# A change to a kernel

A Trainium2 kernel in Tile. Each change is traced through the code before it is run; then its result is given, and at the end why.

## The inputs

From the reference program:

~~~python
kernel_name = 'mk_gnn_ffn_d4_gnn_r16_d9afd5'
~~~

The reference program's inputs, by name, type and shape:

~~~text
x: float32 [625, 512]
src: int32 [20000]
dst: int32 [20000]
edge_type_32: int32 [20000]
edge_weight: float32 [20000]
edge_weight1: float32 [20000, 1]
L0_gnn_weight: float32 [8, 512, 512]
L0_gnn_bias: float32 [512]
L0_ffn_Wg: float32 [512, 16]
L0_ffn_bg: float32 [16]
L0_ffn_We: float32 [16, 512, 512]
L0_ffn_be: float32 [16, 512]
L1_gnn_W_conv: float32 [512, 128]
L1_gnn_b_conv: float32 [128]
L1_gnn_W_lin: float32 [128, 512]
L1_gnn_b_lin: float32 [512]
L1_ffn_gate_weight: float32 [1, 512, 8]
L1_ffn_experts: float32 [8, 512, 512]
L2_gnn_bases: float32 [8, 512, 512]
L2_gnn_w_comp: float32 [32, 8]
L2_gnn_h_bias: float32 [512]
L2_ffn_W_ih: float32 [4, 2048, 512]
L2_ffn_W_hh: float32 [4, 2048, 512]
L2_ffn_b_ih: float32 [4, 2048]
L2_ffn_b_hh: float32 [4, 2048]
L2_ffn_W_sel: float32 [4, 1536]
L2_ffn_b_sel: float32 [4]
L3_gnn_W1: float32 [512, 1024]
L3_gnn_att_src1: float32 [4, 256]
L3_gnn_att_dst1: float32 [4, 256]
L3_gnn_b1: float32 [1024]
L3_gnn_W2: float32 [1024, 1024]
L3_gnn_att_src2: float32 [4, 256]
L3_gnn_att_dst2: float32 [4, 256]
L3_gnn_b2: float32 [1024]
L3_gnn_fcW: float32 [1024, 512]
L3_gnn_fcb: float32 [512]
L3_ffn_r_w1: float32 [512, 128]
L3_ffn_r_b1: float32 [128]
L3_ffn_r_w2: float32 [128, 3]
L3_ffn_r_b2: float32 [3]
L3_ffn_wq0: float32 [512, 512]
L3_ffn_wk0: float32 [512, 512]
L3_ffn_wv0: float32 [512, 512]
L3_ffn_wo0: float32 [512, 512]
L3_ffn_wq1: float32 [512, 512]
L3_ffn_wk1: float32 [512, 256]
L3_ffn_wv1: float32 [512, 256]
L3_ffn_wo1: float32 [512, 512]
L3_ffn_wq2: float32 [512, 512]
L3_ffn_wk2: float32 [512, 64]
L3_ffn_wv2: float32 [512, 64]
L3_ffn_wo2: float32 [512, 512]
~~~

## The kernel

This version passes the check below. Parts that the changes do not touch are left out, as marked.

~~~python
from contextlib import ExitStack
import concourse.bass as bass
import concourse.tile as tile
from concourse import mybir
from concourse._compat import with_exitstack
from concourse.masks import make_identity
F32 = mybir.dt.float32
F16 = mybir.dt.float16
BF16 = mybir.dt.bfloat16
I32 = mybir.dt.int32
U32 = mybir.dt.uint32
AF = mybir.ActivationFunctionType
ALU = mybir.AluOpType
AX = mybir.AxisListType
PSUM = bass.MemoryType.PSUM
DRAM = bass.MemoryType.DRAM
N = 625
D = 512
E = 20000
P = 125
NT = N // P
DC = D // 128
EC = E // P
SPLIT = ((0, 512), (512, N))
class _Kernel:
    def __init__(self, tc, a, out):
        self.tc, self.nc, self.a, self.out = tc, tc.nc, a, out
    def row_bcast(self, ap, n, parts=P):
        return bass.AP(tensor=ap.tensor, offset=ap.offset, ap=[[0, parts], [1, n]])
    def layer_norm(self, pool):
        nc, x = self.nc, self.x
        st = pool.tile([P, NT, 6], F32, name="ln_st")
        mv = pool.tile([P, NT, 2], F32, name="ln_mv")
        rs = pool.tile([P, NT], F32, name="ln_rs")
        xn = pool.tile([P, NT, D], F32, name="ln_x")
# ... lines 36 to 46 left out
    def transpose_nodes(self, src, dst, psum):
        nc = self.nc
        for t in range(NT):
            ps = psum.tile([128, DC, P], F32, name="tr_ps")
            for c in range(DC):
                nc.tensor.transpose(ps[:, c, :], src[:, t, c * 128 : (c + 1) * 128], self.ident[:P, :P])
            nc.vector.tensor_copy(dst[:, :, t * P : (t + 1) * P], ps)
    def setup(self, ctx):
        tc, nc, a = self.tc, self.nc, self.a
        const = self.const = ctx.enter_context(tc.tile_pool(name="const", bufs=1))
        self.dram = ctx.enter_context(tc.tile_pool(name="dram", bufs=1, space=DRAM))
        self.x = const.tile([P, NT, D], F32, name="x")
        nc.sync.dma_start(self.x, a["x"].rearrange("(t p) c -> p t c", p=P))
        self.ident = const.tile([128, 128], F32, name="ident")
        make_identity(nc, self.ident)
        self.eps = const.tile([P, 1], F32, name="eps")
        nc.vector.memset(self.eps, 1e-5)
        self.ones = const.tile([128, 128], F32, name="ones")
        nc.vector.memset(self.ones, 1.0)
        self.iota = const.tile([P, N], F16, name="iota")
        nc.gpsimd.iota(self.iota, pattern=[[1, N]], base=0, channel_multiplier=0,
                       allow_small_or_imprecise_dtypes=True)
        self.node = const.tile([P, NT], F32, name="node")
# ... lines 70 to 72 left out
    def graph(self):
        tc, nc, a, const = self.tc, self.nc, self.a, self.const
        def edges(name, key, dtype):
            e = const.tile([P, EC], dtype, name=name)
            nc.sync.dma_start(e, a[key].rearrange("(p c) -> p c", p=P))
            return e
# ... lines 79 to 83 left out
        self.src = const.tile([P, EC], F32, name="src_f")
        self.dst = const.tile([P, EC], F32, name="dst_f")
        nc.vector.tensor_copy(self.src, self.src_i)
        nc.vector.tensor_copy(self.dst, dst_i)
        self.count = const.tile([P, NT, N], F32, name="count")
        self.deg_w = const.tile([P, NT], F32, name="deg_w")
        with tc.tile_pool(name="graph", bufs=1) as pool, tc.tile_pool(
            name="onehot", bufs=4
        ) as oh, tc.tile_pool(name="graph_ps", bufs=1, space=PSUM) as psum:
            w3 = pool.tile([P, EC, 3], BF16, name="w3")
            rest = pool.tile([P, EC], F32, name="w_rest")
# ... lines 95 to 99 left out
            R = N - 512
            main = [psum.tile([P, 512], F32, name=f"cnt{t}") for t in range(NT)]
            side = [psum.tile([P, 512], F32, name=f"cnt_side{i}") for i in range(2)]
# ... lines 103 to 106 left out
            for c in range(EC):
                s1 = oh.tile([P, N], BF16, name="src_1h")
                d1 = oh.tile([P, N], BF16, name="dst_1h")
# ... lines 110 to 123 left out
    def gather_sum(self, table, width, index, weight, finish):
        tc, nc = self.tc, self.nc
        with tc.tile_pool(name="gather", bufs=6) as gp, tc.tile_pool(
            name="wonehot", bufs=4
        ) as oh, tc.tile_pool(name="gather_ps", bufs=1, space=PSUM) as psum:
            acc = [psum.tile([P, 512], F32, name=f"acc{t}") for t in range(NT)]
            for c in range(EC):
                m = gp.tile([P, width], F32, name="msg")
                nc.gpsimd.indirect_dma_start(
                    out=m, out_offset=None, in_=table,
                    in_offset=bass.IndirectOffsetOnAxis(ap=index[:, c : c + 1], axis=0),
                )
                w1 = oh.tile([P, N], F32, name="dst_w")
                nc.vector.tensor_scalar(w1, self.iota, self.dst[:, c : c + 1], weight[:, c : c + 1],
                                        op0=ALU.is_equal, op1=ALU.mult)
                for t in range(NT):
                    nc.tensor.matmul(acc[t][:, :width], w1[:, t * P : (t + 1) * P], m,
                                     start=c == 0, stop=c == EC - 1)
            for t in range(NT):
                finish(t, acc[t][:, :width])
    def bias_row(self, pool, key, name="bias"):
        b = pool.tile([P, D], F32, name=name)
        self.nc.sync.dma_start(b, self.row_bcast(self.a[key], D))
        return b
    def inv_sqrt(self, pool, deg, name):
        nc = self.nc
        shape = list(deg.shape)
        r = pool.tile(shape, F32, name=name)
        pos = pool.tile(shape, F32, name=name + "_pos")
        nc.vector.tensor_scalar(r, deg, 1e-30, None, op0=ALU.max)
        nc.scalar.activation(r, r, AF.Sqrt)
        nc.vector.reciprocal(r, r)
        nc.vector.tensor_scalar(pos, deg, 0.0, None, op0=ALU.is_gt)
        nc.vector.tensor_mul(r, r, pos)
        return r
    def store(self):
        self.nc.sync.dma_start(self.out.rearrange("(t p) c -> p t c", p=P), self.x)
    def l0_gnn(self):
        tc, nc, a, x = self.tc, self.nc, self.a, self.x
        K = 8
        with ExitStack() as ctx:
            pool = ctx.enter_context(tc.tile_pool(name="ch", bufs=1))
            wp = ctx.enter_context(tc.tile_pool(name="ch_w", bufs=2))
            tp = ctx.enter_context(tc.tile_pool(name="ch_t", bufs=3))
            xn = self.layer_norm(pool)
            bias = self.bias_row(pool, "L0_gnn_bias")
            lap = pool.tile([P, NT, N], F32, name="lap")
            with tc.tile_pool(name="ch_deg", bufs=1) as dp, tc.tile_pool(
                name="ch_deg_ps", bufs=1, space=PSUM
            ) as psum:
                col = psum.tile([P, NT], F32, name="deg_col")
                row = psum.tile([P, 1024], F32, name="deg_row")
# ... lines 176 to 191 left out
            psum = ctx.enter_context(tc.tile_pool(name="ch_ps", bufs=1, space=PSUM))
            acc = [psum.tile([P, D], F32, name=f"ch_acc{t}") for t in range(NT)]
            prev, cur = None, xn
            for k in range(K):
                w = wp.tile([128, DC, D], F32, name="ch_wk")
                nc.sync.dma_start(w, a["L0_gnn_weight"][k].rearrange("(c p) o -> p c o", p=128))
                if k:
                    nxt = tp.tile([P, NT, D], F32, name="ch_x")
                    for t in range(NT):
                        ps = psum.tile([P, D], F32, name="ch_l", bufs=2)
# ... lines 202 to 211 left out
                xT = wp.tile([128, DC, N], F32, name="ch_xT")
                for t in range(NT):
                    ps = psum.tile([128, DC, P], F32, name="ch_tr")
# ... lines 215 to 225 left out
    def l0_ffn(self):
        tc, nc, a, x = self.tc, self.nc, self.a, self.x
        NE = 16
        with tc.tile_pool(name="sw", bufs=1) as pool, tc.tile_pool(
            name="sw_ps", bufs=2, space=PSUM
        ) as psum, tc.tile_pool(name="sw_ps1", bufs=1, space=PSUM) as ps1:
            wg = pool.tile([128, DC, NE], F32, name="wg")
            nc.sync.dma_start(wg, a["L0_ffn_Wg"].rearrange("(c p) e -> p c e", p=128))
            bg = pool.tile([1, NE], F32, name="bg")
            nc.sync.dma_start(bg, a["L0_ffn_bg"].rearrange("(o e) -> o e", o=1))
            xn = self.layer_norm(pool)
            mean = pool.tile([128, DC], F32, name="mean")
            pm = ps1.tile([128, DC], F32, name="mean_ps")
# ... lines 239 to 243 left out
            pl = ps1.tile([1, NE], F32, name="gate_ps")
            for c in range(DC):
                nc.tensor.matmul(pl, mean[:, c : c + 1], wg[:, c, :], start=c == 0, stop=c == DC - 1)
            sc = pool.tile([1, NE], F32, name="scores")
            st = pool.tile([1, 4], F32, name="sm")
# ... lines 249 to 253 left out
            mx = pool.tile([1, 8], F32, name="mx")
            ix = pool.tile([1, 8], U32, name="ix")
            nc.vector.max_with_indices(mx, ix, sc)
            e = nc.sync.value_load(ix[0:1, 0:1], min_val=0, max_val=NE - 1)
            w = pool.tile([128, DC, D], F32, name="we")
# ... lines 259 to 261 left out
            b = pool.tile([1, D], F32, name="be")
            nc.sync.dma_start(b, a["L0_ffn_be"][bass.ds(e, 1), :])
            pg = ps1.tile([P, 1], F32, name="gate_col")
            nc.tensor.matmul(pg, self.ones[:1, :P], mx[:, 0:1], start=True, stop=True)
            gate = pool.tile([P, 1], F32, name="gate")
            nc.vector.tensor_copy(gate, pg)
            xT = pool.tile([128, DC, N], F32, name="xT")
            self.transpose_nodes(xn, xT, psum)
            for t in range(NT):
                ps = psum.tile([P, D], F32, name="y_ps")
# ... lines 272 to 277 left out
    def l1_gnn(self):
        tc, nc, a, x = self.tc, self.nc, self.a, self.x
        H = 128
        with tc.tile_pool(name="gc", bufs=1) as pool:
            wc = pool.tile([128, DC, H], F32, name="wc")
            nc.sync.dma_start(wc, a["L1_gnn_W_conv"].rearrange("(c p) h -> p c h", p=128))
            wl = pool.tile([H, D], F32, name="wl")
            nc.sync.dma_start(wl, a["L1_gnn_W_lin"])
            bc = pool.tile([P, H], F32, name="bc")
            nc.sync.dma_start(bc, self.row_bcast(a["L1_gnn_b_conv"], H))
            bias = self.bias_row(pool, "L1_gnn_b_lin")
            table = self.dram.tile([N, H], F32, name="conv_table")
            xn = self.layer_norm(pool)
            deg = pool.tile([P, NT], F32, name="deg")
            nc.vector.tensor_scalar_add(deg, self.deg_w, 1.0)
            dinv = self.inv_sqrt(pool, deg, "dinv")
            h = pool.tile([P, NT, H], F32, name="h")
            agg = pool.tile([P, NT, H], F32, name="agg")
            with tc.tile_pool(name="gc_ps", bufs=2, space=PSUM) as psum:
                xT = pool.tile([128, DC, N], F32, name="xT")
                self.transpose_nodes(xn, xT, psum)
                for t in range(NT):
                    ps = psum.tile([P, H], F32, name="h_ps")
# ... lines 301 to 304 left out
            nc.sync.dma_start(table.rearrange("(t p) h -> p t h", p=P), h)
            def finish(t, ps):
                nc.vector.tensor_add(agg[:, t, :], ps, h[:, t, :])
                nc.vector.scalar_tensor_tensor(agg[:, t, :], agg[:, t, :], dinv[:, t : t + 1], bc,
                                               op0=ALU.mult, op1=ALU.add)
            self.gather_sum(table, H, self.src_i, self.ew, finish)
            with tc.tile_pool(name="gc_ps2", bufs=2, space=PSUM) as psum, tc.tile_pool(
                name="gc2", bufs=2
            ) as p2:
                for t in range(NT):
                    pt = psum.tile([H, P], F32, name="aggT_ps")
                    nc.tensor.transpose(pt, agg[:, t, :], self.ident[:P, :P])
                    aT = p2.tile([H, P], F32, name="aggT")
                    nc.scalar.copy(aT, pt)
                    ps = psum.tile([P, D], F32, name="lin_ps")
# ... lines 320 to 322 left out
    def l1_ffn(self):
        tc, nc, a, x = self.tc, self.nc, self.a, self.x
        NE, ITERS = 8, 8
        M = N // NE
        with ExitStack() as ctx:
            pool = ctx.enter_context(tc.tile_pool(name="ec", bufs=1))
            p2 = ctx.enter_context(tc.tile_pool(name="ec2", bufs=2))
            psum = ctx.enter_context(tc.tile_pool(name="ec_ps", bufs=2, space=PSUM))
            gw = pool.tile([128, DC, NE], F32, name="gw")
            nc.sync.dma_start(gw, a["L1_ffn_gate_weight"].rearrange("h (c p) e -> p (h c) e", p=128))
            xn = self.layer_norm(pool)
            xT = pool.tile([128, DC, N], F32, name="xT")
            self.transpose_nodes(xn, xT, psum)
            g = pool.tile([P, NT, NE], F32, name="gates")
            for t in range(NT):
                ps = psum.tile([P, NE], F32, name="small_ps")
# ... lines 339 to 342 left out
            for _ in range(ITERS):
                ps = psum.tile([P, NE], F32, name="small_ps")
                for t in range(NT):
                    nc.tensor.matmul(ps, self.ones[:P, :P], g[:, t, :], start=t == 0, stop=t == NT - 1)
                rc = p2.tile([P, NE], F32, name="rc")
                nc.vector.reciprocal(rc, ps)
                nc.vector.tensor_mul(g, g, rc[:, None, :].to_broadcast([P, NT, NE]))
                rr = p2.tile([P, NT], F32, name="rr")
# ... lines 351 to 353 left out
            before = pool.tile([P, NT, N], BF16, name="before")
# ... lines 355 to 357 left out
            gt = pool.tile([P, NT, NE], F32, name="greater")
            eq = pool.tile([P, NT, NE], F32, name="equal")
            scratch = pool.tile([P, N], BF16, name="scratch")
            for e in range(NE):
                pr = psum.tile([P, 1024], F32, name="row_ps", bufs=1)
# ... lines 363 to 366 left out
                row = p2.tile([P, N], F32, name="row")
# ... lines 368 to 376 left out
            sel = pool.tile([P, NT, NE], F32, name="sel")
            nc.vector.tensor_scalar(sel, gt, float(M), None, op0=ALU.is_lt)
            free = pool.tile([P, NT, NE], F32, name="free")
# ... lines 380 to 384 left out
            for e in range(NE):
                w = p2.tile([128, DC, D], F32, name="expert")
                nc.sync.dma_start(w, a["L1_ffn_experts"][e].rearrange("(c p) o -> p c o", p=128))
                for t in range(NT):
                    ps = psum.tile([P, D], F32, name="y_ps")
# ... lines 390 to 392 left out
                    nc.vector.scalar_tensor_tensor(x[:, t, :], ps, sel[:, t, e : e + 1], x[:, t, :],
                                                   op0=ALU.mult, op1=ALU.add)
    def l2_gnn(self):
        tc, nc, a, x = self.tc, self.nc, self.a, self.x
        R, NB = 32, 8
        table = self.dram.tile([R * N, D], F32, name="rel_table")
        with tc.tile_pool(name="rg", bufs=1) as pool, tc.tile_pool(name="rg2", bufs=2) as p2:
            bases = pool.tile([128, NB, DC, D], F32, name="bases")
            for b in range(NB):
                nc.sync.dma_start(bases[:, b], a["L2_gnn_bases"][b].rearrange("(c p) o -> p c o", p=128))
            wc = pool.tile([128, R, NB], F32, name="w_comp")
# ... lines 404 to 407 left out
            with tc.tile_pool(name="rg_ps", bufs=2, space=PSUM) as psum:
                xn = self.layer_norm(pool)
                xT = pool.tile([128, DC, N], F32, name="xT")
                self.transpose_nodes(xn, xT, psum)
                for r in range(R):
                    w = p2.tile([128, DC, D], F32, name="w_rel")
                    nc.scalar.activation(w, bases[:, 0], AF.Copy, scale=wc[:, r, 0:1])
                    wf = w.rearrange("p c o -> p (c o)")
                    for b in range(1, NB):
                        nc.vector.scalar_tensor_tensor(
                            wf, bases[:, b].rearrange("p c o -> p (c o)"), wc[:, r, b : b + 1], wf,
                            op0=ALU.mult, op1=ALU.add,
                        )
                    h = p2.tile([P, NT, D], F32, name="h_rel")
                    for t in range(NT):
                        ps = psum.tile([P, D], F32, name="h_ps")
                        for c in range(DC):
                            nc.tensor.matmul(ps, xT[:, c, t * P : (t + 1) * P], w[:, c, :],
                                             start=c == 0, stop=c == DC - 1)
                        nc.scalar.copy(h[:, t, :], ps)
                    nc.sync.dma_start(
                        table[r * N : (r + 1) * N, :].rearrange("(t p) o -> p t o", p=P), h
                    )
        with tc.tile_pool(name="rs", bufs=1) as pool:
            bias = self.bias_row(pool, "L2_gnn_h_bias")
            row = pool.tile([P, EC], F32, name="row_f")
            idx = pool.tile([P, EC], I32, name="row_i")
            nc.vector.tensor_copy(row, self.type_i)
            nc.vector.scalar_tensor_tensor(row, row, float(N), self.src, op0=ALU.mult, op1=ALU.add)
            nc.vector.tensor_copy(idx, row)
            def finish(t, ps):
                nc.vector.tensor_add(x[:, t, :], x[:, t, :], bias)
                nc.vector.tensor_add(x[:, t, :], ps, x[:, t, :])
            self.gather_sum(table, D, idx, self.ew1, finish)
    def l2_ffn(self):
        tc, nc, a, x = self.tc, self.nc, self.a, self.x
        S, G, B = 4, 8192, 16
        with ExitStack() as ctx:
            wpool = ctx.enter_context(tc.tile_pool(name="whh", bufs=1))
            whh = wpool.tile([128, S, DC, DC, D], F32, name="whh")
            for s in range(S):
                nc.sync.dma_start(
                    whh[:, s].rearrange("p k j n -> p k (j n)"),
                    a["L2_ffn_W_hh"][s].rearrange("k p n -> p k n"),
                )
            wsel = wpool.tile([128, 3 * DC, S], F32, name="wsel")
            nc.sync.dma_start(wsel, a["L2_ffn_W_sel"].rearrange("(k p) s -> p k s", p=128))
            gx = self.dram.tile([N, G], F32, name="gx")
            hs = self.dram.tile([N, D], F32, name="hs")
            xl = self.dram.tile([N, S], F32, name="xl")
            with ExitStack() as gin:
                pool = gin.enter_context(tc.tile_pool(name="gin", bufs=1))
                psum = gin.enter_context(tc.tile_pool(name="gin_ps", bufs=2, space=PSUM))
                xT = pool.tile([128, DC, N], F32, name="xT")
                with tc.tile_pool(name="gin_ln", bufs=1) as lp:
                    self.transpose_nodes(self.layer_norm(lp), xT, psum)
                p2 = gin.enter_context(tc.tile_pool(name="gin2", bufs=2))
                bsel = pool.tile([P, S], F32, name="bsel")
                nc.sync.dma_start(bsel, self.row_bcast(a["L2_ffn_b_sel"], S))
                xls = pool.tile([P, NT, S], F32, name="xls")
                for t in range(NT):
                    ps = psum.tile([P, S], F32, name="xl_ps")
                    for k in range(DC):
                        nc.tensor.matmul(ps, xT[:, k, t * P : (t + 1) * P], wsel[:, 2 * DC + k, :],
                                         start=k == 0, stop=k == DC - 1)
                    nc.vector.tensor_add(xls[:, t, :], ps, bsel)
                nc.sync.dma_start(xl.rearrange("(t p) s -> p t s", p=P), xls)
                wih = a["L2_ffn_W_ih"].rearrange("(k p) g -> p k g", p=128)
                for c in range(G // D):
                    cs = slice(c * D, (c + 1) * D)
                    w = p2.tile([128, DC, D], F32, name="wih")
                    nc.sync.dma_start(w, wih[:, :, cs])
                    b1 = p2.tile([P, D], F32, name="bih")
                    b2 = p2.tile([P, D], F32, name="bhh")
                    nc.scalar.dma_start(b1, self.row_bcast(a["L2_ffn_b_ih"][cs], D))
                    nc.scalar.dma_start(b2, self.row_bcast(a["L2_ffn_b_hh"][cs], D))
                    nc.gpsimd.tensor_add(b1, b1, b2)
                    for t in range(NT):
                        ps = psum.tile([P, D], F32, name="gx_ps")
                        o = p2.tile([P, D], F32, name="gxo", bufs=4)
                        for k in range(DC):
                            nc.tensor.matmul(ps, xT[:, k, t * P : (t + 1) * P], w[:, k, :],
                                             start=k == 0, stop=k == DC - 1)
                        nc.vector.tensor_add(o, ps, b1)
                        nc.sync.dma_start(gx[t * P : (t + 1) * P, cs], o)
            st = ctx.enter_context(tc.tile_pool(name="cell", bufs=1))
            wk = ctx.enter_context(tc.tile_pool(name="cellw", bufs=2))
            psum = ctx.enter_context(tc.tile_pool(name="cell_ps", bufs=2, space=PSUM))
            cT = st.tile([DC, 128], F32, name="c_state")
            hcT = st.tile([128, 2 * DC], F32, name="hc_T")
            hz = st.tile([128, DC, DC * DC], F32, name="h_spread")
            lg = st.tile([1, 8], F32, name="logits")
            nc.vector.memset(hz, 0.0)
            nc.vector.memset(lg, -3.0e38)
            def cell(gates, h, first=False):
                sg = wk.tile([DC, 3, 128], F32, name="sg")
                tg = wk.tile([DC, 128], F32, name="tg")
                nc.scalar.activation(sg, gates[:, 0 : 3 * 128], AF.Sigmoid)
                nc.scalar.activation(tg, gates[:, 3 * 128 :], AF.Tanh)
                if first:
                    nc.vector.tensor_mul(cT, sg[:, 0, :], tg)
                else:
                    ig = wk.tile([DC, 128], F32, name="ig")
                    nc.vector.tensor_mul(cT, cT, sg[:, 1, :])
                    nc.vector.tensor_mul(ig, sg[:, 0, :], tg)
                    nc.vector.tensor_add(cT, cT, ig)
                tcn = wk.tile([DC, 128], F32, name="tcn")
                nc.scalar.activation(tcn, cT, AF.Tanh)
                nc.vector.tensor_mul(h, sg[:, 2, :], tcn)
                ps = psum.tile([128, 2 * DC], F32, name="hc_ps")
                nc.tensor.transpose(ps[:, DC:], cT, self.ident[:DC, :DC])
                nc.tensor.transpose(ps[:, :DC], h, self.ident[:DC, :DC])
                nc.vector.tensor_copy(hcT, ps)
                nc.vector.tensor_copy(
                    hz[:, :, 0 : DC * DC : DC + 1],
                    ps[:, :DC, None].to_broadcast([128, DC, DC]),
                )
            g0 = st.tile([DC, 2, 256], F32, name="g0")
            h0 = st.tile([DC, 128], F32, name="h0")
            nc.sync.dma_start(
                g0, gx[0, :].rearrange("(q j s n) -> s j q n", q=2, j=DC, s=S)[0]
            )
            cell(g0.rearrange("j q n -> j (q n)"), h0, first=True)
            nc.sync.dma_start(hs[0, :].rearrange("(j n) -> j n", j=DC), h0)
            gx_rows = gx.rearrange("t (r n) -> (t r) n", r=8)
            xl_flat = xl.rearrange("(o t) s -> o (t s)", o=1)
            with tc.For_i(0, (N - 1) // B) as i:
                gxb = wk.tile([128, S, 256], F32, name="gxb")
                nc.sync.dma_start(
                    gxb.rearrange("p s n -> p (s n)"), gx_rows[bass.ds(i * (8 * B) + 8, 8 * B), :]
                )
                xlb = wk.tile([1, B, S], F32, name="xlb")
                nc.sync.dma_start(
                    xlb.rearrange("o t s -> o (t s)"), xl_flat[:, bass.ds(i * (S * B) + S, S * B)]
                )
                hb = wk.tile([DC, B, 128], F32, name="hb")
                for t in range(B):
                    pl = psum.tile([1, S], F32, name="lg_ps")
                    for k in range(2 * DC):
                        nc.tensor.matmul(pl, hcT[:, k : k + 1], wsel[:, k, :],
                                         start=k == 0, stop=k == 2 * DC - 1)
                    nc.vector.tensor_add(lg[:, :S], pl, xlb[:, t, :])
                    mx = wk.tile([1, 8], F32, name="mx")
                    ix = wk.tile([1, 8], U32, name="ix")
                    nc.vector.max_with_indices(mx, ix, lg)
                    s = nc.tensor.value_load(ix[0:1, 0:1], min_val=0, max_val=S - 1)
                    pg = psum.tile([DC, D], F32, name="gate_ps")
                    for k in range(DC):
                        for j in range(DC):
                            nc.tensor.matmul(
                                pg, hz[:, k, j * DC : (j + 1) * DC],
                                whh[:, bass.ds(s, 1), k, j, :].rearrange("p o n -> p (o n)"),
                                start=k == 0 and j == 0, stop=False,
                            )
                    for q in range(2):
                        nc.tensor.matmul(
                            pg[:, q * 256 : (q + 1) * 256],
                            self.ident[:, t * 8 + q * DC : t * 8 + (q + 1) * DC],
                            gxb[:, bass.ds(s, 1), :].rearrange("p o n -> p (o n)"),
                            start=False, stop=q == 1,
                        )
                    cell(pg, hb[:, t, :])
                nc.sync.dma_start(
                    hs[bass.ds(i * B + 1, B), :].rearrange("t (j n) -> j t n", j=DC), hb
                )
            for t in range(NT):
                hsb = wk.tile([P, D], F32, name="hsb")
                nc.sync.dma_start(hsb, hs[t * P : (t + 1) * P, :])
                nc.vector.tensor_add(x[:, t, :], x[:, t, :], hsb)
    def l3_gnn(self):
        tc, nc, a, x = self.tc, self.nc, self.a, self.x
        HEADS, HID = 4, 256
        HC = HEADS * HID
        with ExitStack() as ctx:
            pool = ctx.enter_context(tc.tile_pool(name="ga", bufs=1))
            p2 = ctx.enter_context(tc.tile_pool(name="ga2", bufs=2))
            xn = self.layer_norm(pool)
            cnt = pool.tile([P, NT, N], F32, name="cnt_loops")
            neg = pool.tile([P, NT, N], F32, name="neg")
            for t in range(NT):
                nc.vector.scalar_tensor_tensor(cnt[:, t, :], self.iota, self.node[:, t : t + 1],
                                               self.count[:, t, :], op0=ALU.is_equal, op1=ALU.add)
                nc.vector.tensor_scalar(neg[:, t, :], cnt[:, t, :], 0.0, -1e30, op0=ALU.is_equal,
                                        op1=ALU.mult)
            fT = pool.tile([128, HC // 128, N], F32, name="fT")
            with tc.tile_pool(name="ga_tr", bufs=2, space=PSUM) as psum:
                self.transpose_nodes(xn, fT[:, :DC, :], psum)
            def layer(n, kc):
                h = pool.tile([P, NT, HC], F32, name="h")
                att = pool.tile([P, 2, HC], F32, name="att")
                nc.sync.dma_start(att[:, 0, :], self.row_bcast(a[f"L3_gnn_att_src{n}"], HC))
                nc.sync.dma_start(att[:, 1, :], self.row_bcast(a[f"L3_gnn_att_dst{n}"], HC))
                b = pool.tile([128, HC // 128], F32, name="b")
                nc.sync.dma_start(b, a[f"L3_gnn_b{n}"].rearrange("(c p) -> p c", p=128))
                al = pool.tile([P, 2, HEADS, NT], F32, name="al")
                scr = pool.tile([P, HID], F32, name="scr")
                wsrc = a[f"L3_gnn_W{n}"].rearrange("(c p) o -> p c o", p=128)
                with tc.tile_pool(name="ga_h", bufs=2, space=PSUM) as psum:
                    for lo in range(0, HC, 512):
                        w = p2.tile([128, 8, 512], F32, name="w")
                        nc.sync.dma_start(w[:, :kc], wsrc[:, :, lo : lo + 512])
                        for t in range(NT):
                            ps = psum.tile([P, 512], F32, name="h_ps")
                            for c in range(kc):
                                nc.tensor.matmul(ps, fT[:, c, t * P : (t + 1) * P], w[:, c, :],
                                                 start=c == 0, stop=c == kc - 1)
                            nc.scalar.copy(h[:, t, lo : lo + 512], ps)
                for t in range(NT):
                    for hd in range(HEADS):
                        for s in range(2):
                            cs = slice(hd * HID, (hd + 1) * HID)
                            nc.vector.scalar_tensor_tensor(
                                scr, h[:, t, cs], 1.0, att[:, s, cs], op0=ALU.mult, op1=ALU.mult,
                                accum_out=al[:, s, hd, t : t + 1],
                            )
                with tc.tile_pool(name="ga_ps", bufs=2, space=PSUM) as psum:
                    for hd in range(HEADS):
                        attention(h, al, b, hd, psum)
            def attention(h, al, b, hd, psum):
                pr = psum.tile([P, 1024], F32, name="blk_ps")
                for t in range(NT):
                    o = t * P if t < 4 else 512
                    nc.tensor.transpose(pr[:, o : o + P],
                                        al[:, 0, hd, t : t + 1].to_broadcast([P, P]),
                                        self.ident[:P, :P])
                row = p2.tile([P, N], F32, name="row")
                nc.scalar.copy(row[:, : 4 * P], pr[:, : 4 * P])
                nc.scalar.copy(row[:, 4 * P :], pr[:, 512 : 512 + P])
                m = p2.tile([P, NT], F32, name="m")
                sm = p2.tile([P, NT], F32, name="sm")
                ad = al[:, 1, hd, :]
                pT = p2.tile([P, NT, N], F32, name="pT", bufs=1)
                z = p2.tile([P, NT, N], F32, name="z", bufs=1)
# ... lines 641 to 657 left out
                for c in range(HID // 128):
                    cc = hd * (HID // 128) + c
                    ps = psum.tile([128, 1024], F32, name="o_ps")
# ... lines 661 to 668 left out
            with tc.tile_pool(name="ga_fc", bufs=2, space=PSUM) as psum:
                w = p2.tile([128, 8, 512], F32, name="w")
                nc.sync.dma_start(w, a["L3_gnn_fcW"].rearrange("(c p) o -> p c o", p=128))
                for t in range(NT):
                    ps = psum.tile([P, D], F32, name="fc_ps")
# ... lines 674 to 678 left out
    def transpose_square(self, src, dst, t, psum):
        nc = self.nc
        ps = psum.tile([P, 1024], F32, name="blk_ps")
        for k in range(NT):
            o = k * P if k < 4 else 512
            nc.tensor.transpose(ps[:, o : o + P], src[:, k * P : (k + 1) * P], self.ident[:P, :P])
        ts = slice(t * P, (t + 1) * P)
        nc.scalar.copy(dst[:, :4, ts], ps[:, : 4 * P].rearrange("p (k q) -> p k q", q=P))
        nc.vector.tensor_copy(dst[:, 4, ts], ps[:, 512 : 512 + P])
    def l3_ffn(self):
        tc, nc, a, x = self.tc, self.nc, self.a, self.x
        HEADS, DK, NO, RH = 8, 64, 3, 128
        with ExitStack() as ctx:
            pool = ctx.enter_context(tc.tile_pool(name="at", bufs=1))
            p2 = ctx.enter_context(tc.tile_pool(name="at2", bufs=2))
            r1 = pool.tile([128, DC, RH], F32, name="r1")
            nc.sync.dma_start(r1, a["L3_ffn_r_w1"].rearrange("(c p) h -> p c h", p=128))
            rb1 = pool.tile([RH, 1], F32, name="rb1")
            nc.sync.dma_start(rb1, a["L3_ffn_r_b1"].rearrange("(p o) -> p o", o=1))
            r2 = pool.tile([RH, NO], F32, name="r2")
            nc.sync.dma_start(r2, a["L3_ffn_r_w2"])
            rb2 = pool.tile([1, NO], F32, name="rb2")
            nc.sync.dma_start(rb2, a["L3_ffn_r_b2"].rearrange("(o e) -> o e", o=1))
            xn = self.layer_norm(pool)
            xT = pool.tile([128, DC, N], F32, name="xT")
            mean = pool.tile([128, DC], F32, name="mean")
            hid = pool.tile([RH, 1], F32, name="hid")
            sc = pool.tile([1, 8], F32, name="scores")
            st = pool.tile([1, 4], F32, name="sm")
            mx = pool.tile([1, 8], F32, name="mx")
            ix = pool.tile([1, 8], U32, name="ix")
            with tc.tile_pool(name="at_ps0", bufs=1, space=PSUM) as ps1:
                self.transpose_nodes(xn, xT, ps1)
                pm = ps1.tile([128, DC], F32, name="mean_ps")
# ... lines 713 to 717 left out
                ph = ps1.tile([RH, 1], F32, name="hid_ps")
# ... lines 719 to 721 left out
                pl = ps1.tile([1, NO], F32, name="lg_ps")
# ... lines 723 to 733 left out
            for name in ("wq", "wk", "wv", "wo"):
                w = pool.tile([128, DC, D], F32, name=name)
# ... lines 736 to 740 left out
            qT = pool.tile([128, DC, N], F32, name="qT")
            kT = pool.tile([128, DC, N], F32, name="kT")
            v = pool.tile([P, NT, D], F32, name="v")
            oT = pool.tile([128, DC, N], F32, name="oT")
            psum = ctx.enter_context(tc.tile_pool(name="at_ps", bufs=2, space=PSUM))
            for dst, w in ((qT, wq), (kT, wk)):
                for m in range(DC):
                    ps = psum.tile([128, 1024], F32, name="big_ps")
# ... lines 749 to 753 left out
            for t in range(NT):
                ps = psum.tile([P, 1024], F32, name="big_ps")
# ... lines 756 to 760 left out
            for hd in range(HEADS):
                rows, m = slice((hd % 2) * DK, (hd % 2 + 1) * DK), hd // 2
                pT = p2.tile([P, NT, N], F32, name="pT")
                for t in range(NT):
                    ps = psum.tile([P, 1024], F32, name="big_ps")
# ... lines 766 to 768 left out
                    sm = p2.tile([P, 4], F32, name="smx")
                    nc.vector.tensor_reduce(sm[:, 0:1], ps[:, :N], axis=AX.X, op=ALU.max)
                    nc.vector.tensor_scalar_mul(sm[:, 1:2], sm[:, 0:1], -scale)
                    p = p2.tile([P, N], F32, name="p")
# ... lines 773 to 777 left out
                ps = psum.tile([128, 1024], F32, name="big_ps")
# ... lines 779 to 783 left out
            for t in range(NT):
                ps = psum.tile([P, 1024], F32, name="big_ps")
# ... lines 786 to 789 left out
_STAGES = ("l0_gnn", "l0_ffn", "l1_gnn", "l1_ffn", "l2_gnn", "l2_ffn", "l3_gnn", "l3_ffn")
@with_exitstack
def kernel_body(ctx: ExitStack, tc, a, out):
    k = _Kernel(tc, a, out)
    k.setup(ctx)
    for stage in _STAGES:
        getattr(k, stage)()
    k.store()
def _layouts(a):
    import numpy as np
    a = {k: np.asarray(v) for k, v in a.items()}
# ... lines 801 to 810 left out
        sets = []
# ... lines 812 to 820 left out
def kernel(**inputs):
# ... lines 822 to 825 left out
    for name, v in _layouts(inputs).items():
        arrays[f"in_{name}"] = v
        aps[name] = nc.dram_tensor(
            f"in_{name}", v.shape, mybir.dt.from_np(v.dtype), kind="ExternalInput"
        ).ap()
    out = nc.dram_tensor("out", (N, D), F32, kind="ExternalOutput").ap()
# ... lines 832 to 836 left out
~~~

## The check

Each version is built for the chip and then run in the instruction-level simulator with its race detector on. The run must end, and the outputs must be finite and agree with the reference within bounds. A version can fail by a data race, a semaphore race, a deadlock, NaN or inf, wrong values, a read of memory that it has not written, or a refusal by the build. The simulator fills memory that was never written with NaN and refuses most reads of bytes that still belong to an earlier tile. Tile gives a tile its slot at its first write; tiles of one tag take their slots in the order in which the code first writes them, while other ready work may be reordered; a deadlock over slots is found when the kernel is built.

## Change 1, to the kernel above

~~~diff
--- before.py
+++ after.py
@@ -441,20 +441,32 @@
             self.gather_sum(table, D, idx, self.ew1, finish)
     def l2_ffn(self):
         tc, nc, a, x = self.tc, self.nc, self.a, self.x
-        S, G, B = 4, 8192, 16
+        S, G, ROW = 4, 8192, 2052
         with ExitStack() as ctx:
             wpool = ctx.enter_context(tc.tile_pool(name="whh", bufs=1))
             whh = wpool.tile([128, S, DC, DC, D], F32, name="whh")
             for s in range(S):
-                nc.sync.dma_start(
-                    whh[:, s].rearrange("p k j n -> p k (j n)"),
-                    a["L2_ffn_W_hh"][s].rearrange("k p n -> p k n"),
-                )
-            wsel = wpool.tile([128, 3 * DC, S], F32, name="wsel")
-            nc.sync.dma_start(wsel, a["L2_ffn_W_sel"].rearrange("(k p) s -> p k s", p=128))
-            gx = self.dram.tile([N, G], F32, name="gx")
+                for j in range(DC):
+                    rows = a["L2_ffn_W_hh"][s, j].rearrange("(b n) (j g) -> n b j g", n=32, g=D)
+                    for b in range(DC):
+                        nc.sync.dma_start(whh[32 * j : 32 * j + 32, s, b, :, 0:256], rows[:, b, :, 256:512])
+                        nc.sync.dma_start(whh[32 * j : 32 * j + 32, s, b, :, 256:512], rows[:, b, :, 0:256])
+            wsel = wpool.tile([128, DC, S], F32, name="wsel")
+            nc.sync.dma_start(
+                wsel, a["L2_ffn_W_sel"][2 * D : 3 * D, :].rearrange("(k p) s -> p k s", p=128)
+            )
+            wrep = wpool.tile([128, 2, 128], F32, name="wrep")
+            nc.vector.memset(wrep, 0.0)
+            wt = a["L2_ffn_W_sel"].tensor
+            for j in range(DC):
+                for v in range(2):
+                    nc.scalar.dma_start(
+                        wrep[32 * j : 32 * j + S, v, :],
+                        bass.AP(tensor=wt, offset=a["L2_ffn_W_sel"].offset + (v * D + j * 128) * S,
+                                ap=[[1, S], [S, 128]]),
+                    )
+            gxp = self.dram.tile([N, DC, 3, ROW], BF16, name="gxp")
             hs = self.dram.tile([N, D], F32, name="hs")
-            xl = self.dram.tile([N, S], F32, name="xl")
             with ExitStack() as gin:
                 pool = gin.enter_context(tc.tile_pool(name="gin", bufs=1))
                 psum = gin.enter_context(tc.tile_pool(name="gin_ps", bufs=2, space=PSUM))
@@ -464,17 +476,28 @@
                 p2 = gin.enter_context(tc.tile_pool(name="gin2", bufs=2))
                 bsel = pool.tile([P, S], F32, name="bsel")
                 nc.sync.dma_start(bsel, self.row_bcast(a["L2_ffn_b_sel"], S))
+                def summands(out, value, shape):
+                    rest = p2.tile([P] + shape, F32, name="rest_%d" % len(shape))
+                    nc.scalar.copy(out[:, 0], value)
+                    nc.gpsimd.tensor_sub(rest, value, out[:, 0])
+                    nc.scalar.copy(out[:, 1], rest)
+                    nc.vector.tensor_sub(out[:, 2], rest, out[:, 1])
                 xls = pool.tile([P, NT, S], F32, name="xls")
+                xl3 = pool.tile([P, 3, NT, S], BF16, name="xl3")
                 for t in range(NT):
                     ps = psum.tile([P, S], F32, name="xl_ps")
                     for k in range(DC):
-                        nc.tensor.matmul(ps, xT[:, k, t * P : (t + 1) * P], wsel[:, 2 * DC + k, :],
+                        nc.tensor.matmul(ps, xT[:, k, t * P : (t + 1) * P], wsel[:, k, :],
                                          start=k == 0, stop=k == DC - 1)
                     nc.vector.tensor_add(xls[:, t, :], ps, bsel)
-                nc.sync.dma_start(xl.rearrange("(t p) s -> p t s", p=P), xls)
+                summands(xl3, xls, [NT, S])
+                for t in range(NT):
+                    for j in range(DC):
+                        nc.scalar.dma_start(gxp[t * P : (t + 1) * P, j, :, 4 * D :], xl3[:, :, t, :])
                 wih = a["L2_ffn_W_ih"].rearrange("(k p) g -> p k g", p=128)
                 for c in range(G // D):
                     cs = slice(c * D, (c + 1) * D)
+                    off, j, s0 = (256, 0)[c // 8], c // 2 % 4, c % 2 * 2
                     w = p2.tile([128, DC, D], F32, name="wih")
                     nc.sync.dma_start(w, wih[:, :, cs])
                     b1 = p2.tile([P, D], F32, name="bih")
@@ -484,96 +507,144 @@
                     nc.gpsimd.tensor_add(b1, b1, b2)
                     for t in range(NT):
                         ps = psum.tile([P, D], F32, name="gx_ps")
-                        o = p2.tile([P, D], F32, name="gxo", bufs=4)
+                        o = p2.tile([P, D], F32, name="gxo")
+                        o3 = p2.tile([P, 3, D], BF16, name="gxo3")
                         for k in range(DC):
                             nc.tensor.matmul(ps, xT[:, k, t * P : (t + 1) * P], w[:, k, :],
                                              start=k == 0, stop=k == DC - 1)
                         nc.vector.tensor_add(o, ps, b1)
-                        nc.sync.dma_start(gx[t * P : (t + 1) * P, cs], o)
-            st = ctx.enter_context(tc.tile_pool(name="cell", bufs=1))
-            wk = ctx.enter_context(tc.tile_pool(name="cellw", bufs=2))
-            psum = ctx.enter_context(tc.tile_pool(name="cell_ps", bufs=2, space=PSUM))
-            cT = st.tile([DC, 128], F32, name="c_state")
-            hcT = st.tile([128, 2 * DC], F32, name="hc_T")
-            hz = st.tile([128, DC, DC * DC], F32, name="h_spread")
-            lg = st.tile([1, 8], F32, name="logits")
-            nc.vector.memset(hz, 0.0)
-            nc.vector.memset(lg, -3.0e38)
-            def cell(gates, h, first=False):
-                sg = wk.tile([DC, 3, 128], F32, name="sg")
-                tg = wk.tile([DC, 128], F32, name="tg")
-                nc.scalar.activation(sg, gates[:, 0 : 3 * 128], AF.Sigmoid)
-                nc.scalar.activation(tg, gates[:, 3 * 128 :], AF.Tanh)
-                if first:
-                    nc.vector.tensor_mul(cT, sg[:, 0, :], tg)
-                else:
-                    ig = wk.tile([DC, 128], F32, name="ig")
-                    nc.vector.tensor_mul(cT, cT, sg[:, 1, :])
-                    nc.vector.tensor_mul(ig, sg[:, 0, :], tg)
-                    nc.vector.tensor_add(cT, cT, ig)
-                tcn = wk.tile([DC, 128], F32, name="tcn")
-                nc.scalar.activation(tcn, cT, AF.Tanh)
-                nc.vector.tensor_mul(h, sg[:, 2, :], tcn)
-                ps = psum.tile([128, 2 * DC], F32, name="hc_ps")
-                nc.tensor.transpose(ps[:, DC:], cT, self.ident[:DC, :DC])
-                nc.tensor.transpose(ps[:, :DC], h, self.ident[:DC, :DC])
-                nc.vector.tensor_copy(hcT, ps)
-                nc.vector.tensor_copy(
-                    hz[:, :, 0 : DC * DC : DC + 1],
-                    ps[:, :DC, None].to_broadcast([128, DC, DC]),
-                )
-            g0 = st.tile([DC, 2, 256], F32, name="g0")
-            h0 = st.tile([DC, 128], F32, name="h0")
-            nc.sync.dma_start(
-                g0, gx[0, :].rearrange("(q j s n) -> s j q n", q=2, j=DC, s=S)[0]
-            )
-            cell(g0.rearrange("j q n -> j (q n)"), h0, first=True)
-            nc.sync.dma_start(hs[0, :].rearrange("(j n) -> j n", j=DC), h0)
-            gx_rows = gx.rearrange("t (r n) -> (t r) n", r=8)
-            xl_flat = xl.rearrange("(o t) s -> o (t s)", o=1)
-            with tc.For_i(0, (N - 1) // B) as i:
-                gxb = wk.tile([128, S, 256], F32, name="gxb")
-                nc.sync.dma_start(
-                    gxb.rearrange("p s n -> p (s n)"), gx_rows[bass.ds(i * (8 * B) + 8, 8 * B), :]
-                )
-                xlb = wk.tile([1, B, S], F32, name="xlb")
-                nc.sync.dma_start(
-                    xlb.rearrange("o t s -> o (t s)"), xl_flat[:, bass.ds(i * (S * B) + S, S * B)]
-                )
-                hb = wk.tile([DC, B, 128], F32, name="hb")
-                for t in range(B):
-                    pl = psum.tile([1, S], F32, name="lg_ps")
-                    for k in range(2 * DC):
-                        nc.tensor.matmul(pl, hcT[:, k : k + 1], wsel[:, k, :],
-                                         start=k == 0, stop=k == 2 * DC - 1)
-                    nc.vector.tensor_add(lg[:, :S], pl, xlb[:, t, :])
-                    mx = wk.tile([1, 8], F32, name="mx")
-                    ix = wk.tile([1, 8], U32, name="ix")
-                    nc.vector.max_with_indices(mx, ix, lg)
-                    s = nc.tensor.value_load(ix[0:1, 0:1], min_val=0, max_val=S - 1)
-                    pg = psum.tile([DC, D], F32, name="gate_ps")
-                    for k in range(DC):
-                        for j in range(DC):
-                            nc.tensor.matmul(
-                                pg, hz[:, k, j * DC : (j + 1) * DC],
-                                whh[:, bass.ds(s, 1), k, j, :].rearrange("p o n -> p (o n)"),
-                                start=k == 0 and j == 0, stop=False,
-                            )
-                    for q in range(2):
-                        nc.tensor.matmul(
-                            pg[:, q * 256 : (q + 1) * 256],
-                            self.ident[:, t * 8 + q * DC : t * 8 + (q + 1) * DC],
-                            gxb[:, bass.ds(s, 1), :].rearrange("p o n -> p (o n)"),
-                            start=False, stop=q == 1,
-                        )
-                    cell(pg, hb[:, t, :])
-                nc.sync.dma_start(
-                    hs[bass.ds(i * B + 1, B), :].rearrange("t (j n) -> j t n", j=DC), hb
-                )
+                        summands(o3, o, [D])
+                        for s in range(2):
+                            at = (s0 + s) * D + off
+                            nc.sync.dma_start(gxp[t * P : (t + 1) * P, j, :, at : at + 256],
+                                              o3[:, :, s * 256 : (s + 1) * 256])
+            self.recurrence(ctx, whh, wrep, gxp, hs)
+            pool = ctx.enter_context(tc.tile_pool(name="hsb", bufs=2))
             for t in range(NT):
-                hsb = wk.tile([P, D], F32, name="hsb")
+                hsb = pool.tile([P, D], F32, name="hsb")
                 nc.sync.dma_start(hsb, hs[t * P : (t + 1) * P, :])
                 nc.vector.tensor_add(x[:, t, :], x[:, t, :], hsb)
+    def recurrence(self, ctx, whh, wrep, gxp, hs):
+        tc, nc = self.tc, self.nc
+        S, ROW, HB = 4, 2052, 5
+        PE, DVE, ACT, SP = nc.tensor, nc.vector, nc.scalar, nc.sync
+        st = ctx.enter_context(tc.tile_pool(name="cell", bufs=1))
+        psum = ctx.enter_context(tc.tile_pool(name="cell_ps", bufs=1, space=PSUM))
+        f = lambda name, *shape: st.tile([128, *shape], F32, name=name)
+        c, cf, ig, so, tg, tcn, ow, hT = (f(n, 128) for n in ("c", "cf", "ig", "so", "tg", "tcn", "ow", "hT"))
+        sif, scr, pa, hb = f("sif", 256), f("scr", 2, 128), f("pa", 2), f("hb", 2 * HB, 128)
+        mx = st.tile([1, 8], F32, name="mx")
+        ix = st.tile([1, 8], U32, name="ix")
+        gs = st.tile([128, ROW], BF16, name="gs")
+        pick = st.tile([128, 128], BF16, name="pick")
+        quarter = f("quarter", DC)
+        three = st.tile([128, 1], BF16, name="three")
+        sets = f("sets", S)
+        A = psum.tile([128, D], F32, name="gate_a")
+        B = psum.tile([128, D], F32, name="gate_b")
+        lg = psum.tile([1, D], F32, name="logits")
+        nc.vector.tensor_reduce(
+            quarter, self.ident[:, : 3 * DC].rearrange("p (j q) -> p j q", q=3), axis=AX.X, op=ALU.add
+        )
+        nc.vector.tensor_copy(
+            pick.rearrange("p (j r) -> p j r", r=32), quarter[:, :, None].to_broadcast([128, DC, 32])
+        )
+        nc.vector.tensor_copy(three, quarter[:, 0:1])
+        nc.vector.tensor_reduce(
+            sets, self.ident.rearrange("p (j r) -> p r j", r=32)[:, :S, :], axis=AX.X, op=ALU.add
+        )
+        nc.vector.memset(gs, 0.0)
+        nc.vector.memset(c, 0.0)
+        nc.vector.memset(lg[:, :8], -3.0e38)
+        sem = lambda n: tc.alloc_semaphore("cell_" + n)
+        s_gx, s_free, s_a, s_b, s_lg, s_act, s_c, s_v, s_pc, s_ph, s_h, s_ix, s_t, s_out = (
+            sem(n) for n in "gx free a b lg act c v pc ph h ix t out".split()
+        )
+        def after(ins, s, value):
+            return ins.wait_op(s, value, "sem-ge")
+        def gates(s, wait=None):
+            for j in range(DC):
+                q = slice(32 * j, 32 * j + 32)
+                PE.matmul(A[q, :384], pick[:, q], gs[:, s * D + 128 : (s + 1) * D],
+                          start=True, stop=wait is None)
+            for j in range(DC):
+                q = slice(32 * j, 32 * j + 32)
+                m = PE.matmul(B[q, :128], pick[:, q], gs[:, s * D : s * D + 128],
+                              start=True, stop=wait is None)
+            m.then_inc(s_free)
+            if wait is None:
+                return
+            for out, lo, hi, done in ((A[:, :384], 128, D, s_a), (B[:, :128], 0, 128, s_b)):
+                for b in range(DC):
+                    for j in range(DC):
+                        m = PE.matmul(out[32 * j : 32 * j + 32], hT[:, 32 * b : 32 * b + 32],
+                                      whh[:, s, b, j, lo:hi], start=False, stop=b == DC - 1)
+                        if wait:
+                            wait(m)
+                            wait = None
+                m.then_inc(done)
+        with tc.tile_critical():
+            after(PE.nop(), s_gx, 16)
+            gates(0)
+            PE.nop().then_inc(s_a)
+            PE.nop().then_inc(s_b)
+            step, rows, picks = (PE.alloc_register("cell_" + n) for n in ("step", "rows", "picks"))
+            PE.reg_mov(step, 1)
+            PE.reg_mov(rows, 32)
+            PE.reg_mov(picks, 2)
+            with PE.Fori(0, N - 1):
+                after(PE.matmul(lg[:, :S], three, gs[:, S * D :], start=True, stop=False), s_gx, rows)
+                after(PE.matmul(lg[:, :S], pa[:, 0:1], sets, start=False, stop=False), s_pc, step)
+                after(PE.matmul(lg[:, :S], pa[:, 1:2], sets, start=False, stop=True), s_ph, step).then_inc(s_lg)
+                after(PE.reg_add(rows, rows, 16), s_ix, picks)
+                s = PE.value_load(ix[0:1, 0:1], min_val=0, max_val=S - 1)
+                for arm in PE.Switch(s, S):
+                    gates(arm, lambda m: after(m, s_t, step))
+                PE.reg_add(step, step, 1)
+                PE.reg_add(picks, picks, 2)
+            for t in range(N):
+                after(ACT.activation(sif, A[:, 128:384], AF.Sigmoid), s_a, t + 1).then_inc(s_act)
+                ACT.activation(tg, A[:, 0:128], AF.Tanh).then_inc(s_act)
+                after(ACT.activation(so, B[:, 0:128], AF.Sigmoid), s_b, t + 1).then_inc(s_act)
+                after(ACT.activation(tcn, c, AF.Tanh), s_c, t + 1).then_inc(s_act)
+            for t in range(N):
+                h = hb[:, t % (2 * HB), :]
+                after(DVE.tensor_mul(cf, sif[:, 128:256], c), s_act, 4 * t + 1).then_inc(s_v)
+                after(DVE.tensor_mul(ig, sif[:, 0:128], tg), s_act, 4 * t + 2).then_inc(s_v)
+                after(DVE.tensor_add(c, cf, ig), s_v, 3 * t + 2).then_inc(s_c)
+                if t < N - 1:
+                    after(
+                        DVE.scalar_tensor_tensor(scr[:, 0], c, 1.0, wrep[:, 1], op0=ALU.mult,
+                                                 op1=ALU.mult, accum_out=pa[:, 0:1]), s_c, t + 1,
+                    ).then_inc(s_pc)
+                after(DVE.tensor_mul(ow, so, wrep[:, 0]), s_act, 4 * t + 3).then_inc(s_v)
+                if t < N - 1:
+                    DVE.wait_ge(s_v, 3 * t + 3)
+                    after(
+                        DVE.scalar_tensor_tensor(scr[:, 1], ow, 1.0, tcn, op0=ALU.mult,
+                                                 op1=ALU.mult, accum_out=pa[:, 1:2]), s_act, 4 * t + 4,
+                    ).then_inc(s_ph)
+                if t >= 2 * HB:
+                    DVE.wait_ge(s_out, 16 * (t // HB - 1))
+                after(DVE.tensor_mul(h, so, tcn), s_act, 4 * t + 4).then_inc(s_h)
+                if t < N - 1:
+                    after(DVE.max(mx, lg[:, :8]), s_lg, t + 1).then_inc(s_ix)
+                    after(DVE.max_index(ix, mx, lg[:, :8]), s_ix, 2 * t + 1).then_inc(s_ix)
+                    after(DVE.transpose(hT, h), s_h, t + 1).then_inc(s_t)
+            for t in range(N):
+                d = SP.dma_start(gs[: 3 * DC, :], gxp[t].rearrange("j q g -> (j q) g"))
+                if t:
+                    after(d, s_free, t)
+                d.then_inc(s_gx, 16)
+                if t % HB == HB - 1:
+                    g = t // HB
+                    after(
+                        SP.dma_start(
+                            hs[g * HB : (g + 1) * HB, :].rearrange("t (j n) -> j t n", j=DC),
+                            hb.rearrange("(j r) t n -> j r t n", r=32)[:, 0, g % 2 * HB : (g % 2 + 1) * HB, :],
+                        ), s_h, t + 1,
+                    ).then_inc(s_out, 16)
+            SP.wait_ge(s_out, 16 * (N // HB))
     def l3_gnn(self):
         tc, nc, a, x = self.tc, self.nc, self.a, self.x
         HEADS, HID = 4, 256
~~~

### Trace

1. Hunks in order.
- Header: `B` goes, `ROW = 2052` comes.
- `whh` loads become 128 strided DMAs; `wsel` shrinks to 4 blocks; `wrep` is memset and filled by 8 DMAs; DRAM tile `gxp` [N, 4, 3, 2052] BF16 replaces `gx` and `xl`.
- `summands` splits fp32 into three bf16 parts: tags `rest_1`, `rest_2`, tiles `xl3`, `gxo3`; `gxo` goes from 4 to 2 buffers.
- The `For_i` loop and `cell` are removed; `recurrence` adds tiles, PSUM `A`, `B`, `lg`, 14 semaphores and one critical section with PE, ACT, DVE and SP streams.
- `hsb` gets its own pool.

2. Gate order. Old columns were i, f, o (sigmoid) and g (tanh). The new load puts old 256:512 first, giving o, g, i, f. `gates` sends 0:128 to `B` (o) and 128:512 to `A` (g, i, f). ACT takes `A[:, 128:384]` as i, f, `A[:, 0:128]` as g, and `B` as o. `cf` uses `sif[:, 128:256]`, which is f. For `gxp`, chunk c=0 gives off 256, j 0, s0 0; c=15 gives off 0, j 3, s0 2, `at` up to 1536, ending inside 2048. Both agree.

3. Products. `quarter[p, j]` is 1 for p in 3j..3j+2, so `pick` adds the three parts of quarter j into 32 rows, matching the 12 rows of `gs`; rows 12 and up are zero. `DVE.transpose` works in 32×32 blocks: `hT[32j+n, 32b+c]` is h[128j+32b+n], and `whh[32j+n, s, b]` holds row (b n) of block j. `sets` sums the rows with p % 32 = r; `wrep[32j+s, v]` carries h weights at v=0 and c weights at v=1. The logits have all three terms, and columns 4 to 7 of `lg` keep -3e38.

4. Space while `gin` is open, per partition: `whh` 131072, `wsel` and `wrep` about 1088, `xT` about 10016, small tiles 256, `gin2` 16384+8192+4096+6144+4096+192 = 39104. Printed constants come to about 26.4 KB, plus 640 for each edge array; five arrays bring the total to about 211.2 KB, against about 212,800. It is tight, and the number of constants lies in left-out lines 70 to 72 and 79 to 83. No refusal can be concluded.

5. PSUM. `A`, `B`, `lg` take one bank each. Per quadrant, `pick` has `start=True` and `whh` has `start=False`, so the bits add as intended. Does step t+1 overwrite `A` while ACT reads it? PE waits for `s_ix` at 2(t+1); `max` follows `tensor_mul(h, so, tcn)`, which waited for `s_act` 4t+4. All four ACT reads are done. `lg` is rewritten only after `s_ix` showed `max_index` complete.

6. `gs` and `s_gx`. DMA t waits for `s_free` t, set by the last `B` pick matmul; TensorE matmuls complete in order. The first loop trip waits for 32, then 48, the last for 10000. DMA t+1 cannot start before DMA t was consumed, so these increments never overlap.

7. DVE counts. `s_v` rises by 3 a step: the add waits for 3t+2, `ow` is waited at 3t+3. `s_act` rises by 4. Step 0: 1, 2, 3, 4; step 300: 1201 to 1204; step 624: 2497 to 2500. The `pa` reads wait for `s_pc` and `s_ph`; the rewrite at t+1 follows `s_lg`. `hT` is rewritten after `s_act` 4t+4, behind the `B` matmuls. `c` initially 0 makes the first product right. These close.

8. Deadlock? SP at t=4 waits for `s_h` 5, needing only rows 0 to 4, all already issued. DVE at t=10 waits for `s_out` 16, and group 0 was issued before row 5. At t=624 the wait is 16·123, below the issued count. No cycle appears.

9. `PE.nop().then_inc(s_a)` after `gates(0)`. Does ACT's wait for `s_a` 1 prove that the matmuls landed? The Trainium skill's PSUM page says that an increment on a trailing nop is not a completion signal: the sequencer only waits for dispatch. Nothing else orders ACT's first reads of `A` and `B` behind those matmuls. This is a possible data race at t=0, provided the check models a nop as the page does. Later steps attach `then_inc(done)` to the matmul itself.

10. `s_out`. Every store of `hb` adds 16 to it. Group 0 is issued after `s_h` 5, group 1 after `s_h` 10. SP has no wait on `s_out` between them; its waits are `s_free` and `s_h`, neither of which counts group 0's increment. DVE at t=10 then runs `DVE.wait_ge(s_out, 16 * (t // HB - 1))`, that is 16, before overwriting `hb[:, 0, :]`, which group 0 reads.

11. Can group 1's increments meet that wait? Group 1 is issued once `s_h` is 10, which may precede the wait at t=10. The Trainium skill's DMA page says that completion is not FIFO per issuing engine, and that two DMAs in flight on one semaphore can fill each other's count. So 16 can be a mixture of both groups. The same holds at t=15, value 32 with groups 0 to 2 issued, and up to t=620, value 1968. Only the final `SP.wait_ge(s_out, 2000)` counts everything. In simulated time group 0 would normally be done after five more steps, but duration alone does not order the two groups' increments.

12. Remaining. Each `hb` half holds five rows, and the destination rows g·5 to g·5+4 are right. `ix` is read by `value_load` after `s_ix` showed it written. `hs` is read after the critical section, whose end waits for 2000.

13. Forecast. Values, banks and counts agree. Two orderings are unsupported: the nop increments at step 0, which matter only if the nop is modelled outside the engine's order, and the shared `s_out`, where two unordered DMA increments can satisfy one wait every five steps. The second rests on explicit DMA behaviour and is a textbook ambiguous wait, so a semaphore race is forecast, with the nop as the rival data race and a pass possible if same-queue DMAs are taken as ordered.

Verdict before the run: it fails with a semaphore race (chance of passing: 40 in 100).

### Result

The version read memory that it had not written, or went out of bounds.

~~~text
RuntimeError: Attempt to read data for psum tensor gate_a_11509 (id: 454) accessed memory that's potentially conflicting with
  - tr_ps_10100 (line 50, id: 368)
~~~

## Trying a fix

Step 9 found this: `gate_a` is PSUM tile `A`. At t=0 `PE.nop().then_inc(s_a)` can release ACT before `gates(0)` has written it, so its bytes still belong to `tr_ps` of line 50. `s_b` has the same slip. The unordered `s_out` increments of steps 10 and 11 are mended too.

~~~diff
--- before.py
+++ after.py
@@ -566,11 +566,13 @@
             for j in range(DC):
                 q = slice(32 * j, 32 * j + 32)
-                PE.matmul(A[q, :384], pick[:, q], gs[:, s * D + 128 : (s + 1) * D],
-                          start=True, stop=wait is None)
+                m = PE.matmul(A[q, :384], pick[:, q], gs[:, s * D + 128 : (s + 1) * D],
+                              start=True, stop=wait is None)
+            if wait is None:
+                m.then_inc(s_a)
             for j in range(DC):
                 q = slice(32 * j, 32 * j + 32)
                 m = PE.matmul(B[q, :128], pick[:, q], gs[:, s * D : s * D + 128],
                               start=True, stop=wait is None)
-            m.then_inc(s_free)
+            m.then_inc(s_b if wait is None else s_free)
             if wait is None:
                 return
@@ -587,6 +589,4 @@
             after(PE.nop(), s_gx, 16)
             gates(0)
-            PE.nop().then_inc(s_a)
-            PE.nop().then_inc(s_b)
             step, rows, picks = (PE.alloc_register("cell_" + n) for n in ("step", "rows", "picks"))
             PE.reg_mov(step, 1)
@@ -634,9 +634,13 @@
             for t in range(N):
                 d = SP.dma_start(gs[: 3 * DC, :], gxp[t].rearrange("j q g -> (j q) g"))
-                if t:
-                    after(d, s_free, t)
+                if t == 1:
+                    after(d, s_b, 1)
+                elif t:
+                    after(d, s_free, t - 1)
                 d.then_inc(s_gx, 16)
                 if t % HB == HB - 1:
                     g = t // HB
+                    if g:
+                        SP.wait_ge(s_out, 16 * g)
                     after(
                         SP.dma_start(
~~~

The last matmul into `A` and the last into `B` now raise `s_a` and `s_b` on completion, one increment each. `s_free` starts at step 1, so load 1 waits for `s_b` 1 and load t for `s_free` t-1. Each store now follows the previous one's full count, which adds no cycle. The risk is a second fault hidden so far: the first run stopped at step 0, before the register waits and `Switch` arms were tried. Chance of passing: 77 in 100.

The patched version passed the check.

The run bears out the increments on the matmuls and accepts the new waits. It did not test the `s_out` line alone, and the patched version was not run on a chip. The patch cures the fault. `SP.wait_ge(s_out, 16 * g)` gives up the overlap of two `hb` stores and holds later `gs` loads behind it; one semaphore for each half of `hb` would keep both. The forecast's "stopped at step 0" is inferred, as the message names no step.

## Why change 1 failed

The deciding rule is in the Trainium skill's PSUM page: the sequencer waits only until earlier instructions are dispatched, so an increment on a trailing nop can fire while matmuls are in flight, whereas an engine-attached one fires on completion. Before the change Tile set every semaphore of these lines.

A chip would be exposed too (not run): ACT could read old bank contents as gates, and a TensorE write beside a ScalarE read in one bank and quadrant raises `PSUM_COLLISION` by that page.

The trace in hindsight. Step 9 reached the lines. The race it named is in the code, but the run ended in the refusal of the early read, an outcome that it did not name; its proviso on how the check models a nop was fair, and the run met it. Step 13 then ranked it below `s_out` and forecast a semaphore race, which the run did not report.

Not checked was what the bank held at that moment. `A` is a fresh tile of pool `cell_ps`, nothing writes it before `gates(0)`, and an earlier PSUM tile had used the space. The stated check refuses a read of bytes that belong to an earlier tile, so an early read at step 0 ends there, before t=10, where the `s_out` wait first matters.

Steps 10 and 11 describe a race that the code does contain: group 1's increments are ordered neither after the wait at t=10 nor after the increments of group 0 that it counts. Whether the checker objects to it was not run. In the patched version `SP.wait_ge(s_out, 16 * g)` puts each store behind the full count of the groups before it, so the wait for 16 can count group 0 alone.

To carry over. Where a hand-written semaphore announces that an engine's work is complete, check that the increment sits on the last instruction of that work, on a later compute instruction of that engine or on a drain, not on a trailing nop with neither a wait for that work nor a drain before it. If the tile is fresh there, an early read can meet a previous owner's bytes or memory that was never written.
